# A change to a kernel

A Trainium2 kernel in raw Bass. Each change is traced through the code before it is run; then its result is given, and at the end why.

## The inputs

The reference program's inputs, by name, type and shape:

~~~text
L0_attn_x: float32 [8, 256, 128]
L0_attn_Wq: float32 [1024, 128]
L0_attn_Wk: float32 [1024, 128]
L0_attn_Wv: float32 [2048, 128]
L0_attn_Wb: float32 [16, 128]
L0_attn_Wa: float32 [16, 128]
L0_attn_A_log: float32 [16]
L0_attn_dt_bias: float32 [16]
L0_attn_Wo: float32 [128, 2048]
L0_attn_conv_q: float32 [1024, 4]
L0_attn_conv_k: float32 [1024, 4]
L0_attn_conv_v: float32 [2048, 4]
L0_ffn_weight: float32 [128, 128]
L1_attn_wq: float32 [128, 128]
L1_attn_wk: float32 [32, 128]
L1_attn_wv: float32 [32, 128]
L1_attn_wo: float32 [128, 128]
L1_ffn_Wr: float32 [8, 128]
L1_ffn_Wg: float32 [8, 512, 128]
L1_ffn_Wu: float32 [8, 512, 128]
L1_ffn_Wd: float32 [8, 128, 512]
~~~

## The kernel

This version passes the check below. Parts that the changes do not touch are left out, as marked.

~~~python
import concourse.bass as bass
from concourse import mybir
from contextlib import ExitStack
F32 = mybir.dt.float32
BF16 = mybir.dt.bfloat16
ALU = mybir.AluOpType
ACT = mybir.ActivationFunctionType
AX = mybir.AxisListType
NB, T, D = 8, 256, 128
H, DK, DV = 16, 64, 128
NE, DFF = 8, 512
NP = NB // 2
NT = 16
GH = 2
NG = H // GH
NJ = GH * 4
NN = NP * NG
RK = 10
LAG = 9
def flat(a):
    names = "abcde"[:len(a.shape) - 1]
    return a.rearrange("p " + " ".join(names) + " -> p (" + " ".join(names) + ")")
def program(nc, x_d, wqkv_d, conv_d, wab_d, gate_d, wo_d, sgn_d, awq_d, awk_d, awv_d, awo_d,
            wr_d, wg_d, wu_d, wd_d, acst_d, ident_d, bmask_d, emask_d, lmask_d, sel_d, reset_d, tri_d, out_d):
    with ExitStack() as ctx:
        def sb(name, shape, dt=F32):
            return ctx.enter_context(nc.sbuf_tensor(name, shape, dt))
        def sem(name):
            return ctx.enter_context(nc.semaphore(name))
        bank = [ctx.enter_context(nc.psum_tensor(f"bank{i}", [128, 512], F32)) for i in range(8)]
        X = sb("X", [128, NT, 128])
# ... lines 32 to 36 left out
        sel = sb("sel", [128, 8, 16])
# ... lines 38 to 42 left out
        WQ = sb("WQ", [128, 6144])
        wqkv = WQ[:, 0:4096]
        wo = WQ[:, 4096:6144].rearrange("p (h d) -> p h d", h=H)
        SM = sb("SM", [128, 5896])
# ... lines 47 to 52 left out
        G = [gt[:, k, :] for k in range(6)]
        KQ = sb("KQ", [128, RK, 2, 2, 256])
        AMt = sb("AM", [128, 3, GH, 2, 768])
        YF = sb("YF", [128, NJ, 128])
        YP = sb("YP", [128, NJ, 64])
        XP = sb("XP", [128, NJ, 64])
        SU = sb("SU", [128, 1056])
# ... lines 60 to 65 left out
        scratch = nc.dram_tensor("scratch", (4, 12, 32, 32), F32, kind="Internal").ap()
        PP = sb("PP", [128, NJ, 64])
        Vt = sb("V", [128, 4, GH, 4, 128])
        U = sb("U", [128, GH, 4, 128])
        ky = sb("ky", [128, 2, 2, 259])
        vy = sb("vy", [128, 2, 2, 259])
        kc = sb("kc", [128, 2, 512])
        vc = sb("vc", [128, 2, 512])
# ... lines 74 to 78 left out
        RR = sb("RR", [128, 2, 4, GH])
# ... lines 80 to 91 left out
        PT = [AMf[:, i * 512:(i + 1) * 512] for i in range(8)]
        HB = [AMf[:, 4096 + i * 512:4608 + i * 512] for i in range(8)]
        QT = AMf[:, 8192:9216].bitcast(BF16).rearrange("p (x m t) -> p x m t", x=2, m=4)
        YFf = flat(YF[:, :, :])
        KT = YFf[:, 0:256].bitcast(BF16).rearrange("p (x t) -> p x t", x=2)
        V9 = YFf[:, 256:328].rearrange("p (c g d) -> p c g d", c=2, g=4)
        MX = YFf[:, 336:368].rearrange("p (c x m g) -> p c x m g", c=2, x=2, m=4)
        MXf = YFf[:, 336:368]
        RC = YFf[:, 368:400].rearrange("p (c h) -> p c h", c=2)
        MXP = flat(U[:, :, :, :]).bitcast(BF16).rearrange("p (c x m n) -> p c x m n", c=2, x=2, m=4)
        CT = flat(YP[:, :, :])[:, 0:256].rearrange("p (c n) -> p c n", c=2)
        CTT = flat(YP[:, :, :])[:, 256:512]
# ... lines 104 to 106 left out
        RG = [et[:, 0, :], et[:, 1, :], qb[:, 0, :], qb[:, 1, :]]
        CMP = flat(XP[:, :, :])[:, 0:256].rearrange("p (t a b) -> p t a b", t=4, a=8)
        CM2 = flat(XP[:, :, :])[:, 256:512].rearrange("p (t a b) -> p t a b", t=4, a=8)
        LG = sb("LG", [128, 4, 8])
        SC = sb("SC", [128, 4, 8])
        S1 = sb("S1", [128, 4])
        CB = sb("CB", [128, 2, 4, 8])
# ... lines 114 to 121 left out
        s_kproj, s_kcopy, s_ktap, s_kconv, s_ktanh, s_kfin, s_ksq, s_ksel = (
            sem(f"s_k{n}") for n in ("proj", "copy", "tap", "conv", "tanh", "fin", "sq", "sel"))
        s_vproj, s_vcopy, s_vtap, s_vconv, s_vtanh, s_vfin, s_vtr, s_vV = (
            sem(f"s_v{n}") for n in ("proj", "copy", "tap", "conv", "tanh", "fin", "tr", "V"))
        s_gab, s_gd, s_ga, s_gn, s_gl, s_gs = (sem(f"s_g{n}") for n in ("ab", "d", "a", "n", "l", "s"))
# ... lines 127 to 138 left out
        s_de, s_dx, s_dv, s_dr, s_dc, s_et, s_ec, s_eo, s_ex = (
            sem(f"s_{n}") for n in ("de", "dx", "dv", "dr", "dc", "et", "ec", "eo", "ex"))
        s_rp, s_rd, s_re, s_cb = (sem(f"s_{n}") for n in ("rp", "rd", "re", "cb"))
        s_g, s_u, s_rg, s_h, s_dn, s_xe = (sem(f"s_{n}") for n in ("g", "u", "rg", "h", "dn", "xe"))
        def ct_of(t):
            return (1 - t % 2) * 8 + (t // 2) % 8
        def wide(b):
            return b[:, :].rearrange("p (j n) -> p j n", j=NJ)
        def mask(lv, q):
            return lmask[q, lv:lv + 1, :].to_broadcast([q.stop - q.start, NJ, 64])
        def N4(n):
            return AMt[:, n % 3].rearrange("p h b (c n) -> p (h b) c n", c=3)
        def OT(n):
            return Vt[:, n % 4].rearrange("p h t n -> p h (t n)")
        ALL = slice(0, 128)
        NORMS = [("l0", p, 4 * p, 4, xT[:, p % 3, :]) for p in range(NP)]
# ... lines 155 to 161 left out
        NI = {(a, i): k for k, (a, i, _, _, _) in enumerate(NORMS)}
        GROUPS = [(g, c) for g in range(4) for c in range(2)]
        BSTEPS = [(0, g, 0) for g in range(4)] + [(1, g, m0) for g in range(4) for m0 in (0, 2)]
        DSTEPS = [(g, c, t) for g in range(4) for c in range(2) for t in range(c + 1)]
        NS_SET = 13
        NSU = 29
        block = ctx.enter_context(nc.Block())
        @block.sync
        def _(e):
            e.dma_start(X[:, :, :], x_d.rearrange("b (c p) d -> p (b c) d", p=128)).then_inc(l_x, 16)
            e.dma_start(ident[:, :], ident_d).then_inc(l_id, 16)
            e.dma_start(wqkv, wqkv_d).then_inc(l_wq, 16)
            e.dma_start(conv[:, :, :], conv_d).then_inc(l_cv, 16)
            e.dma_start(wab[:, :], wab_d).then_inc(l_wab, 16)
            e.dma_start(gate[:, 0:2], gate_d).then_inc(l_gate, 16)
            e.dma_start(sel[:, :, :], sel_d).then_inc(l_sel, 16)
            e.dma_start(emask[:, :], emask_d).then_inc(l_em, 16)
            e.dma_start(bmask[:, :], bmask_d).then_inc(l_idp, 16)
# ... lines 180 to 184 left out
            e.wait_ge(s_set, NS_SET)
            def rows(n):
                p, g, sl = n // NG, n % NG, n % 2
                hs = slice(g * GH, g * GH + GH)
                e.wait_ge(s_gs, 10 * p + 10)
                if n >= 2:
                    e.wait_ge(s_ge, 6 * (n - 2) + 6)
                for k in range(3):
                    for r in range(3):
                        if k == 0:
                            e.dma_start(CRt[r:r + 1, sl, :, :], spl[hs, r, :]).then_inc(s_rows[sl], 16)
                        else:
                            e.dma_start(DRt[3 + r:4 + r, sl, :, :, k - 1, :],
                                        spl[hs, 3 * k + r, :].rearrange("h (b t) -> h b t", b=2)).then_inc(s_rows[sl], 16)
            def blocks(n):
                e.wait_ge(s_am, 6 * n + 6)
                if n:
                    e.wait_ge(s_bi, 64 * n)
                for a in range(4):
                    e.dma_start(scratch[a].rearrange("m r t -> r m t"),
                                N4(n)[32 * a:32 * a + 32, :, :, 32 * a:32 * a + 32].rearrange("r m c t -> r (m c) t")).then_inc(s_bo[a], 16)
                if n:
                    e.wait_ge(s_tt, n)
                for a in range(4):
                    e.wait_ge(s_bo[a], 16 * n + 16)
                    e.dma_start(SU[32 * a:32 * a + 8, 0:1024], scratch[a].rearrange("(m c) r t -> m c (r t)", c=3)[:, 0:2, :]).then_inc(s_bi, 16)
            for s in range(NN + LAG + 1):
                n8, n10 = s - LAG + 1, s - LAG - 1
                if 0 <= n10 < NN: blocks(n10)
                if 0 <= n8 < NN: rows(n8)
            e.wait_ge(s_gk, 6 * NN)
            e.dma_start(awqc, awq_d).then_inc(l_aw, 16)
            e.dma_start(awkc, awk_d).then_inc(l_aw, 16)
# ... lines 218 to 221 left out
            for i in range(4):
                e.dma_start(wg[:, 2 * i:2 * i + 2, :], wg_d[:, 2 * i:2 * i + 2, :]).then_inc(l_gu[2 * i], 16)
                e.dma_start(wu[:, 2 * i:2 * i + 2, :], wu_d[:, 2 * i:2 * i + 2, :]).then_inc(l_gu[2 * i + 1], 16)
            e.wait_ge(s_vproj, 2 * NN)
            e.dma_start(wd, wd_d).then_inc(l_wd, 16)
            for t in range(NT):
# ... lines 228 to 232 left out
        def _(e):
            def norm(key, b, free, value):
                i = NI[key]
                _, _, _, w, _ = NORMS[i]
                e.wait_ge(s_nxn, i + 1)
                e.wait_ge(free, value)
                if i:
                    e.wait_ge(s_nxT, i)
                for k in range(w):
                    ins = e.transpose(b[:, k * 128:(k + 1) * 128], xn[:, k, :], ident[:, :])
                ins.then_inc(s_ntr, 1)
            def kproj(t):
                m, p = t // 2, t // 16
                if t % 16 == 0:
                    e.wait_ge(s_nxT, p + 1)
                elif t % 16 == 10:
                    e.wait_ge(s_gd, 5 * p + 5)
                if t:
                    e.wait_ge(s_ktap, t)
                ct = ct_of(t)
                e.matmul(bank[0][:, :], wqkv[:, ct * 128:(ct + 1) * 128], xT[:, p % 3, :],
                         start=True, stop=True).then_inc(s_kproj, 1)
            def ksel(t):
                i8, kq, p = (t // 2) % 8, t % 2, t // 16
                rows = bank[7][32 + 32 * kq:48 + 32 * kq, :]
                if p and i8 == 0:
                    e.wait_ge(s_gn, 2 * p)
                e.wait_ge(s_ksq, t + 1)
                e.matmul(rows, sel[:, i8, :], kc[:, t % 2, :], start=i8 == 0, stop=i8 == 7).then_inc(s_ksel, 1)
            def gates(p):
                e.wait_ge(s_ktap, 16 * p + 10)
                e.matmul(bank[0][32:48, :], wab[:, 0:16], xT[:, p % 3, :], start=True, stop=True).then_inc(s_gab, 1)
                e.matmul(bank[0][64:80, :], wab[:, 16:32], xT[:, p % 3, :], start=True, stop=True).then_inc(s_gab, 1)
            def vproj(v):
                n, hh = v // 2, v % 2
                ct = 16 + v % 16
                if hh:
                    e.wait_ge(s_vtap, v)
                elif n:
                    e.wait_ge(s_vV, v)
                e.matmul(bank[1][:, :], wqkv[:, ct * 128:(ct + 1) * 128], xT[:, (n // NG) % 3, :],
                         start=True, stop=True).then_inc(s_vproj, 1)
            def vtr(v):
                n, hh = v // 2, v % 2
                if hh:
                    e.wait_ge(s_vV, v)
                else:
                    e.wait_ge(s_vtap, v + 2)
                e.wait_ge(s_vfin, v + 1)
                for k in range(4):
                    ins = e.transpose(bank[1][:, k * 128:(k + 1) * 128], vc[:, hh, k * 128:(k + 1) * 128], ident[:, :])
                ins.then_inc(s_vtr, 1)
            def gram(n, i):
# ... lines 286 to 289 left out
                CR, DR = CRt[:, sl], DRt[:, sl]
# ... lines 291 to 310 left out
            def block_of(n, j, q, a):
                return N4(n)[64 * q:64 * q + 64, j // 2, j % 2, a:a + 64]
            def fill(k):
                for _ in range(k):
                    e.matmul(bank[7][96:128, :], identb[:, 0:32], idle[:, :], start=True, stop=True)
# ... lines 316 to 342 left out
            def inv_c(n):
                e.wait_ge(s_id, n + 1)
                for j in range(NJ):
                    ins = e.matmul(bank[4][64:128, j * 64:j * 64 + 64], block_of(n, j, 0, 64), XP[0:64, j, :],
                                   start=True, stop=True)
                ins.then_inc(s_ic, 1)
            def inv_d(n):
                e.wait_ge(s_in, n + 1)
                for j in range(NJ):
                    ins = e.matmul(bank[5][0:64, j * 64:j * 64 + 64], PP[64:128, j, :], YP[64:128, j, :],
                                   start=True, stop=True)
                ins.then_inc(s_yfd, 1)
            def solve1(n):
                V = Vt[:, n % 4]
                if n:
                    e.wait_ge(s_r1, n)
                e.wait_ge(s_yfo, n + 1)
                e.wait_ge(s_yfc, 2 * n + 2)
                e.wait_ge(s_vV, 2 * n + 2)
                for k in range(2 * GH):
                    ins = e.matmul(bank[6][:, k * 128:(k + 1) * 128], YF[:, 2 * k, :], V[:, k // 2, 2 * (k % 2), :],
                                   start=True, stop=True)
                ins.then_inc(s_u1p, 1)
            def solve2(n):
                AM = AMt[:, n % 3]
                e.wait_ge(s_u1, n + 1)
                for k in range(2 * GH):
                    ins = e.matmul(bank[6][:, k * 128:(k + 1) * 128], AM[:, k // 2, k % 2, 128:256],
                                   U[:, k // 2, 2 * (k % 2), :], start=True, stop=True)
                ins.then_inc(s_v2p, 1)
            def solve3(n):
                V = Vt[:, n % 4]
                e.wait_ge(s_v2, n + 1)
                for k in range(2 * GH):
                    ins = e.matmul(bank[6][:, k * 128:(k + 1) * 128], YF[:, 2 * k + 1, :], V[:, k // 2, 2 * (k % 2) + 1, :],
                                   start=True, stop=True)
                ins.then_inc(s_u2p, 1)
            def out(n, hh):
                AM = AMt[:, n % 3]
# ... lines 382 to 392 left out
            def squares(n):
                e.wait_ge(s_ot, 2 * n + 2)
                for hh in range(GH):
                    for k in range(4):
                        ins = e.matmul(bank[6][:, k * GH + hh:k * GH + hh + 1], qb[:, hh, k * 128:(k + 1) * 128], cst[:, 0:1],
                                       start=True, stop=True)
                ins.then_inc(s_ms, 1)
            def wout(n, hh):
# ... lines 401 to 407 left out
                else:
                    e.wait_ge(s_x, 8 * n + 4)
                h = (n % NG) * GH + hh
                for k in range(4):
                    ins = e.matmul(bank[4][:, k * 128:(k + 1) * 128], OT(n)[:, hh, k * 128:(k + 1) * 128], wo[:, h, :],
                                   start=True, stop=True)
                ins.then_inc(s_wo, 1)
            e.wait_ge(l_id, 16)
            norm(("l0", 0), bank[0], l_x, 16)
            e.wait_ge(s_set, NS_SET)
            for w in (l_wq, l_sel, l_wab, l_wo):
                e.wait_ge(w, 16)
            for s in range(NN + LAG + 3):
                g, i, j, w = s - LAG, s - LAG - 1, s - LAG - 2, s - LAG - 3
                has_k, has_g, has_i, has_j, has_w = s < NN, 0 <= g < NN, 0 <= i < NN, 0 <= j < NN, w >= 0
                if has_k: kproj(2 * s)
                else: fill(4)
                if 0 < g <= NN: vtr(2 * g - 1)
                fill(2)
                if has_j: inv_a(j, 1)
                if has_g: gram(g, 0)
                fill(2)
                if has_j: inv_b(j, 1)
                if has_k: kproj(2 * s + 1)
                else: fill(4)
                if has_g: gram(g, 1)
# ... lines 434 to 463 left out
            def signed(p):
                norm(("sg", p), bank[5], s_nxT, NI["sg", p])
                if p:
                    signed_mm(p - 1)
            def signed_mm(p):
                if p == 0:
                    e.wait_ge(s_sgn, 1)
                else:
                    e.wait_ge(s_sgx, p)
                e.wait_ge(s_nxT, NI["sg", p] + 1)
                x = xT[:, (p + 1) % 3, :]
                for k in range(4):
                    ins = e.matmul(bank[4][:, k * 128:(k + 1) * 128], x[:, k * 128:(k + 1) * 128], sgn[:, :],
                                   start=True, stop=True)
                ins.then_inc(s_sgp, 1)
# ... lines 479 to 588 left out
            def router(p):
                x = xT[:, (p + 1) % 2, :]
                e.wait_ge(s_nxT, NI["ex", p] + 1)
                if p == 0:
                    e.wait_ge(s_sgx, NP)
                else:
                    e.wait_ge(s_xe, 32 * p)
                for k in range(4):
                    ins = e.matmul(bank[4][:, k * 8:k * 8 + 8], x[:, k * 128:(k + 1) * 128], wr, start=True, stop=True)
                ins.then_inc(s_rp, 1)
            def gu(p, ex, jj):
                x = xT[:, (p + 1) % 2, :]
                f = 32 * p + 4 * ex + jj
                if p == 0 and jj == 0 and ex % 2 == 0:
                    e.wait_ge(l_gu[ex], 16)
                    e.wait_ge(l_gu[ex + 1], 16)
                if f >= 2:
                    e.wait_ge(s_rg, f - 1)
                e.matmul(bank[f % 2][:, :], wg[:, ex, jj * 128:(jj + 1) * 128], x, start=True, stop=True).then_inc(s_g, 1)
                if f >= 2:
                    e.wait_ge(s_h, f - 1)
                e.matmul(bank[2 + f % 2][:, :], wu[:, ex, jj * 128:(jj + 1) * 128], x, start=True, stop=True).then_inc(s_u, 1)
# ... lines 611 to 648 left out
        def _(e):
            def norm(key):
                i = NI[key]
                _, _, _, w, home = NORMS[i]
                e.wait_ge(s_ntr, i + 1)
                return e.activation(home[:, 0:w * 128], norm_bank[key[0]][:, 0:w * 128], ACT.Copy).then_inc(s_nxT, 1)
            norm_bank = {"l0": bank[0], "sg": bank[5], "at": bank[5], "ex": bank[5]}
            def kcopy(t):
                e.wait_ge(s_kproj, t + 1)
                if t >= 2:
                    e.wait_ge(s_kfin, t - 1)
                    e.wait_ge(s_ksel, t - 1)
                e.activation(ky[:, t % 2, :, 3:259], bank[0][:, :].rearrange("p (b t) -> p b t", b=2), ACT.Copy).then_inc(s_kcopy, 1)
                e.activation(kc[:, t % 2, :], bank[0][:, :], ACT.Copy, scale=conv[:, ct_of(t), 3:4]).then_inc(s_ktap, 1)
            def ktanh(t):
                e.wait_ge(s_kconv, 3 * t + 3)
                e.activation(ky[:, t % 2, :, 3:259], kc[:, t % 2, :].rearrange("p (b t) -> p b t", b=2), ACT.Tanh).then_inc(s_ktanh, 1)
            def ksq(t):
                e.wait_ge(s_kfin, t + 1)
                e.activation(kc[:, t % 2, :].rearrange("p (b t) -> p b t", b=2), KQ[:, (t // 2) % RK, :, t % 2, :], ACT.Square).then_inc(s_ksq, 1)
            def vcopy(v):
                e.wait_ge(s_vproj, v + 1)
                if v >= 2:
                    e.wait_ge(s_vfin, v - 1)
                e.activation(vy[:, v % 2, :, 3:259], bank[1][:, :].rearrange("p (b t) -> p b t", b=2), ACT.Copy).then_inc(s_vcopy, 1)
                if v >= 2:
                    e.wait_ge(s_vtr, v - 1)
                e.activation(vc[:, v % 2, :], bank[1][:, :], ACT.Copy, scale=conv[:, 16 + v % 16, 3:4]).then_inc(s_vtap, 1)
            def vtanh(v):
                e.wait_ge(s_vconv, 3 * v + 3)
                e.activation(vy[:, v % 2, :, 3:259], vc[:, v % 2, :].rearrange("p (b t) -> p b t", b=2), ACT.Tanh).then_inc(s_vtanh, 1)
            def vV(v):
                n, hh = v // 2, v % 2
                e.wait_ge(s_vtr, v + 1)
                if n >= 4:
                    e.wait_ge(s_wo, 2 * (n - 4) + 2)
                e.activation(Vt[:, n % 4, hh, :, :], bank[1][:, :].rearrange("p (t n) -> p t n", t=4), ACT.Copy).then_inc(s_vV, 1)
            def gates(p):
                a = 6 * p
                e.wait_ge(s_gab, 2 * p + 2)
                e.activation(G[3], bank[0][64:80, :], ACT.Abs).then_inc(s_ga, 1)
                e.wait_ge(s_gd, 5 * p + 1)
                e.activation(G[1], G[0], ACT.Abs).then_inc(s_ga, 1)
                e.wait_ge(s_ga, a + 1)
                e.activation(G[3], G[3], ACT.Exp, scale=-1.0).then_inc(s_ga, 1)
                e.wait_ge(s_ga, a + 2)
                e.activation(G[1], G[1], ACT.Exp, scale=-1.0).then_inc(s_ga, 1)
                e.wait_ge(s_ga, a + 3)
                e.activation(G[3], G[3], ACT.Ln, bias=cst[32:48, 0:1]).then_inc(s_ga, 1)
                e.wait_ge(s_ga, a + 4)
                e.activation(G[1], G[1], ACT.Ln, bias=cst[32:48, 0:1]).then_inc(s_ga, 1)
            def lengths1(p):
                e.wait_ge(s_gn, 2 * p + 1)
                e.activation(G[4], G[4], ACT.Ln).then_inc(s_gl, 1)
                e.wait_ge(s_gn, 2 * p + 2)
                e.activation(G[5], G[5], ACT.Ln).then_inc(s_gl, 1)
            def lengths2(p):
                if p:
                    e.wait_ge(s_rows[0], 144 * 4 * p)
                    e.wait_ge(s_rows[1], 144 * 4 * p)
                for k, r in enumerate((0, 1, 5)):
                    e.wait_ge(s_gs, 10 * p + (2, 4, 4)[k])
                    e.activation(spl[:, 3 * k, :], G[r], ACT.Copy).then_inc(s_gl, 1)
            def lengths3(p):
                for k, r in enumerate((0, 1, 5)):
                    e.wait_ge(s_gs, 10 * p + 5 + k)
                    e.activation(spl[:, 3 * k + 1, :], G[r], ACT.Copy).then_inc(s_gl, 1)
            def exp(n, i):
                q = 6 * n + i
                e.wait_ge(s_ge, q + 1)
                if q >= 2:
                    e.wait_ge(s_am, q - 1)
                e.activation(et[:, q % 2, :], bank[2][:, :], ACT.Exp).then_inc(s_exp, 1)
            def inv_yf(n):
                e.wait_ge(s_iy, 2 * n + 2)
                if n:
                    e.wait_ge(s_u2p, n)
                e.activation(YF[0:64, :, 0:64], YP[0:64], ACT.Copy).then_inc(s_yfc, 1)
                e.activation(YF[64:128, :, 64:128], YP[64:128], ACT.Copy).then_inc(s_yfc, 1)
            def inv_o(n):
                e.wait_ge(s_yfd, n + 1)
                if n:
                    e.wait_ge(s_u2p, n)
                e.activation(YF[0:64, :, 64:128], wide(bank[5])[0:64], ACT.Copy).then_inc(s_yfo, 1)
            def u1(n):
                e.wait_ge(s_u1p, n + 1)
                if n:
                    e.wait_ge(s_o, 2 * n)
                e.activation(U[:, :, 0:4:2, :], bank[6][:, :].rearrange("p (h b n) -> p h b n", h=GH, b=2), ACT.Copy).then_inc(s_u1, 1)
            def u2(n):
                e.wait_ge(s_u2p, n + 1)
                e.activation(U[:, :, 1:4:2, :], bank[6][:, :].rearrange("p (h b n) -> p h b n", h=GH, b=2), ACT.Copy).then_inc(s_u2, 1)
            def ot(n, hh):
                e.wait_ge(s_o, 2 * n + hh + 1)
                if n:
                    e.wait_ge(s_ms, n)
                e.activation(qb[:, hh, :], bank[6][:, :], ACT.Square).then_inc(s_osq, 1)
                e.activation(OT(n)[:, hh, :], bank[6][:, :], ACT.Copy).then_inc(s_ot, 1)
            e.wait_ge(l_gate, 16)
            e.activation(gate[:, 2:3], gate[:, 0:1], ACT.Exp).then_inc(s_gexp, 1)
            norm(("l0", 0))
            e.wait_ge(s_set, NS_SET)
            for s in range(NN + LAG + 3):
                g, i, j, w = s - LAG, s - LAG - 1, s - LAG - 2, s - LAG - 3
                has_k, has_g, has_i, has_j, has_w = s < NN, 0 <= g < NN, 0 <= i < NN, 0 <= j < NN, w >= 0
                has_l, p = s % NG == 0 and 0 < s <= NN, s // NG - 1
                if has_k: kcopy(2 * s)
                if has_l: lengths1(p)
                if 0 < g <= NN: vV(2 * g - 1)
                if has_g: exp(g, 0)
                if has_k: kcopy(2 * s + 1)
                if has_j: inv_yf(j)
                if has_l: lengths2(p)
                if has_g: exp(g, 1)
                if has_k: ktanh(2 * s)
# ... lines 764 to 787 left out
            def split1(j, i):
                f = 5 * j + i
                if i == 0:
                    e.wait_ge(s_akb, j + 1)
                else:
                    e.wait_ge(s_aq, 4 * j + i)
                if f >= 2:
                    e.wait_ge(s_ad, f - 1)
                src = kb if i == 0 else bank[6 + (i - 1) % 2][:, :]
                e.activation(ab[f % 2].bitcast(BF16)[:, 0:512], src, ACT.Copy).then_inc(s_a1, 1)
            def split2(j, i):
                f = 5 * j + i
                e.wait_ge(s_ay, f + 1)
                e.activation(ab[f % 2].bitcast(BF16)[:, 512:1024], yb[f % 2], ACT.Copy).then_inc(s_a2, 1)
            def prob(j, a):
                f = 12 * j + a
                e.wait_ge(s_de, f + 1)
                if f >= 8:
                    e.wait_ge(s_dv, (f - 8) // 3 + 1)
                e.activation(PT[f % 8], bank[6 + a % 2][:, :], ACT.Exp, scale=8.0 ** -0.5).then_inc(s_dx, 1)
            def att(j, i):
# ... lines 809 to 821 left out
                elif i == 38:
                    e.wait_ge(s_et, j + 1)
                    e.activation(CTT, bank[5][:, 0:256], ACT.Copy).then_inc(s_ec, 1)
            def relu(p, ex, jj):
                f = 32 * p + 4 * ex + jj
                e.wait_ge(s_g, f + 1)
                if f >= 4:
                    e.wait_ge(s_h, f - 3)
                e.activation(RG[f % 4], bank[f % 2][:, :], ACT.Relu).then_inc(s_rg, 1)
# ... lines 831 to 846 left out
        def _(e):
            def norm(key):
                i = NI[key]
                _, _, t0, w, _ = NORMS[i]
                s = st[:, i % 2, :]
                st6, mv, rs = (s[:, o:o + k * 4].rearrange("p (k w) -> p k w", k=4) for o, k in ((0, 6), (24, 2), (32, 2)))
                for k in range(w):
                    ins = e.bn_stats(st6[:, k, :], X[:, t0 + k, :])
                ins.then_inc(s_nst, 1)
                e.wait_ge(s_nst, i + 1)
                for k in range(w):
                    ins = e.bn_aggr(mv[:, k, :], st6[:, k, :])
                ins.then_inc(s_nag, 1)
                e.wait_ge(s_nag, i + 1)
                e.tensor_scalar(rs[:, 0:w, 0], mv[:, 0:w, 1], 1e-5, None, ALU.add).then_inc(s_nvar, 1)
            def norm2(key):
                i = NI[key]
                _, _, t0, w, _ = NORMS[i]
                s = st[:, i % 2, :]
                mv, rs = (s[:, o:o + k * 4].rearrange("p (k w) -> p k w", k=4) for o, k in ((24, 2), (32, 2)))
                e.wait_ge(s_nrs, i + 1)
                if i:
                    e.wait_ge(s_ntr, i)
                for k in range(w):
                    ins = e.tensor_scalar(xn[:, k, :], X[:, t0 + k, :], mv[:, k, 0:1], rs[:, k, 0:1], ALU.subtract, ALU.mult)
                ins.then_inc(s_nxn, 1)
            def conv3(c, y, ct, s_c, v):
                for k in range(3):
                    if k:
                        e.wait_ge(s_c, 3 * v + k)
                    e.scalar_tensor_tensor(c, y[:, :, k:k + 256], conv[:, ct, k:k + 1], c, ALU.mult, ALU.add).then_inc(s_c, 1)
            def k2(t):
                return kc[:, t % 2, :].rearrange("p (b t) -> p b t", b=2)
            def v2(v):
                return vc[:, v % 2, :].rearrange("p (b t) -> p b t", b=2)
            def kconv(t):
                e.wait_ge(s_kcopy, t + 1)
                e.wait_ge(s_ktap, t + 1)
                conv3(k2(t), ky[:, t % 2], ct_of(t), s_kconv, t)
            def kfin(t):
                m = t // 2
                e.wait_ge(s_ktanh, t + 1)
                if m >= RK:
                    e.wait_ge(s_gk, 6 * (m - RK) + 6)
                e.scalar_tensor_tensor(KQ[:, m % RK, :, t % 2, :], ky[:, t % 2, :, 3:259], 1.0, k2(t), ALU.add, ALU.mult).then_inc(s_kfin, 1)
            def vconv(v):
                e.wait_ge(s_vcopy, v + 1)
                e.wait_ge(s_vtap, v + 1)
                conv3(v2(v), vy[:, v % 2], 16 + v % 16, s_vconv, v)
            def vfin(v):
                e.wait_ge(s_vtanh, v + 1)
                e.scalar_tensor_tensor(v2(v), vy[:, v % 2, :, 3:259], 1.0, v2(v), ALU.add, ALU.mult).then_inc(s_vfin, 1)
            def gates1(p):
                e.wait_ge(s_gab, 2 * p + 1)
                e.tensor_scalar(G[0], bank[0][32:48, :], gate[:, 1:2], None, ALU.add).then_inc(s_gd, 1)
            def gates2(p):
                a, d = 6 * p, 5 * p
                e.wait_ge(s_ga, 6 * p + 6)
                e.scalar_tensor_tensor(G[1], G[0], 0.0, G[1], ALU.max, ALU.add).then_inc(s_gd, 1)
                e.wait_ge(s_gd, d + 2)
                e.tensor_scalar(G[1], G[1], gate[:, 3:4], None, ALU.mult).then_inc(s_gd, 1)
                e.scalar_tensor_tensor(G[3], bank[0][64:80, :], 0.0, G[3], ALU.min, ALU.subtract).then_inc(s_gd, 1)
                e.wait_ge(s_gd, d + 3)
                e.tensor_tensor_scan(G[2], reset, G[1], 0.0, ALU.mult, ALU.add).then_inc(s_gd, 1)
            def lengths1(p):
                e.wait_ge(s_ksel, 16 * p + 16)
                e.tensor_scalar(G[4], bank[7][32:48, :], 1e-12, None, ALU.max).then_inc(s_gn, 1)
                e.tensor_scalar(G[5], bank[7][64:80, :], 1e-12, None, ALU.max).then_inc(s_gn, 1)
            def lengths2(p):
                d, l = 10 * p, 8 * p
                e.wait_ge(s_gl, l + 1)
                e.scalar_tensor_tensor(G[1], G[4], -0.5, G[2], ALU.mult, ALU.add).then_inc(s_gs, 1)
                e.scalar_tensor_tensor(G[0], G[4], -0.5, G[2], ALU.mult, ALU.subtract).then_inc(s_gs, 1)
                e.wait_ge(s_gs, d + 1)
                e.wait_ge(s_gl, l + 2)
                e.scalar_tensor_tensor(G[5], G[5], -0.5, G[2], ALU.mult, ALU.add).then_inc(s_gs, 1)
                e.scalar_tensor_tensor(G[1], G[3], 0.6931471805599453, G[1], ALU.add, ALU.add).then_inc(s_gs, 1)
            def lengths3(p):
                l = 8 * p
                for k, r in enumerate((0, 1, 5)):
                    e.wait_ge(s_gl, l + 3 + k)
                    e.tensor_tensor(G[r], G[r], spl[:, 3 * k, :], ALU.subtract).then_inc(s_gs, 1)
            def lengths4(p):
                l = 8 * p
                for k, r in enumerate((0, 1, 5)):
                    e.wait_ge(s_gl, l + 6 + k)
                    e.tensor_tensor(spl[:, 3 * k + 2, :], G[r], spl[:, 3 * k + 1, :], ALU.subtract).then_inc(s_gs, 1)
            def am(n, i):
                q = 6 * n + i
                hh, part = i // 3, i % 3
                AM = AMt[:, n % 3]
# ... lines 938 to 947 left out
            def inv_0(n):
# ... lines 949 to 952 left out
                TT = flat(PP[:, :, :]).rearrange("p (t m) -> p t m", t=16)
# ... lines 954 to 961 left out
            def inv_p(n, lv):
                e.wait_ge(s_ia, 2 * n + lv + 1)
                e.tensor_tensor(PP[:, :, :], wide(bank[4]), mask(lv, ALL), ALU.mult).then_inc(s_ip, 1)
            def inv_y(n, lv):
                e.wait_ge(s_ib, 2 * n + lv + 1)
                e.tensor_tensor(YP[:, :, :], YP[:, :, :], wide(bank[5]), ALU.subtract).then_inc(s_iy, 1)
                if lv == 0:
                    e.wait_ge(s_iy, 2 * n + 1)
                    e.transpose(XP[:, :, :], YP[:, :, :]).then_inc(s_ix, 1)
                else:
                    e.tensor_tensor(XP[0:64], XP[0:64], wide(bank[4])[0:64], ALU.subtract).then_inc(s_id, 1)
            def inv_n(n):
                e.wait_ge(s_ic, n + 1)
                e.tensor_scalar(PP[64:128], wide(bank[4])[64:128], -1.0, None, ALU.mult).then_inc(s_in, 1)
            def solve2(n):
                V = Vt[:, n % 4]
                e.wait_ge(s_v2p, n + 1)
                e.tensor_tensor(V[:, :, 1:4:2, :], V[:, :, 1:4:2, :], bank[6][:, :].rearrange("p (h b n) -> p h b n", h=GH, b=2),
                                ALU.subtract).then_inc(s_v2, 1)
            def rms(n):
                e.wait_ge(s_ms, n + 1)
                if n:
                    e.wait_ge(s_r2, n)
                e.tensor_scalar(RR[:, 0, :, :], bank[6][:, 0:4 * GH].rearrange("p (t h) -> p t h", t=4), 1.0 / 128, 1e-6,
                                ALU.mult, ALU.add).then_inc(s_r1, 1)
            def wout(n, hh):
                p, f = n // NG, 2 * n + hh
                e.wait_ge(s_wo, f + 1)
                if hh == 0:
                    e.wait_ge(s_r2, n + 1)
                for k in range(4):
                    t = 4 * p + k
                    if f:
                        e.wait_ge(s_x, 4 * (f - 1) + k + 1)
                    e.scalar_tensor_tensor(X[:, t, :], bank[4][:, k * 128:(k + 1) * 128], RR[:, 1, k, hh:hh + 1], X[:, t, :],
                                           ALU.mult, ALU.add).then_inc(s_x, 1)
# ... lines 998 to 1000 left out
            norm(("l0", 0))
            e.memset(ky[:, :, :, 0:3], 0.0).then_inc(s_set, 1)
            e.memset(vy[:, :, :, 0:3], 0.0).then_inc(s_set, 1)
            e.wait_ge(l_id, 16)
# ... lines 1005 to 1014 left out
            e.memset(DRt[:, :, :, :, :, :], 1.0).then_inc(s_set, 1)
            e.wait_ge(s_gexp, 1)
            e.tensor_scalar(gate[:, 3:4], gate[:, 2:3], -1.0, None, ALU.mult).then_inc(s_set, 1)
            e.wait_ge(s_set, NS_SET)
            for w in (l_idp, l_lm, l_rs):
                e.wait_ge(w, 16)
            for s in range(NN + LAG + 3):
                g, i, j, w = s - LAG, s - LAG - 1, s - LAG - 2, s - LAG - 3
                has_k, has_g, has_i, has_j, has_w = s < NN, 0 <= g < NN, 0 <= i < NN, 0 <= j < NN, w >= 0
                has_l, p = s % NG == 0 and 0 < s <= NN, s // NG - 1
                has_n = s % NG == NG - 1 and s + 1 < NN
                if has_l: lengths1(p)
                if 0 < g <= NN: vfin(2 * g - 1)
                if has_j: inv_p(j, 1)
                if has_k: kconv(2 * s)
                if has_l: lengths2(p)
                if has_g: am(g, 0)
                if has_j: inv_y(j, 1)
# ... lines 1033 to 1057 left out
            def signed(p):
                e.wait_ge(s_sgp, p + 1)
                e.tensor_tensor(X[:, 4 * p:4 * p + 4, :], X[:, 4 * p:4 * p + 4, :], bank[4][:, :].rearrange("p (t n) -> p t n", t=4),
                                ALU.add).then_inc(s_sgx, 1)
            e.wait_ge(s_x, 8 * NN)
            for p in range(NP):
                norm(("sg", p))
# ... lines 1065 to 1083 left out
            def split1(j, i):
                f = 5 * j + i
                c = 2 if i == 0 else 0
                src = kb if i == 0 else bank[6 + (i - 1) % 2][:, :]
                e.wait_ge(s_a1, f + 1)
                e.scalar_tensor_tensor(yb[f % 2], ab[f % 2].bitcast(BF16)[:, 0:512], acst[:, c:c + 1], src, ALU.mult, ALU.add).then_inc(s_ay, 1)
            def split2(j, i):
                f = 5 * j + i
                c = 2 if i == 0 else 0
                if i == 0:
                    dst = KT.rearrange("p x t -> p (x t)")
                else:
                    r = i - 1
                    dst = QT[:, r // 2, 2 * (r % 2):2 * (r % 2) + 2, :].rearrange("p m t -> p (m t)")
                e.wait_ge(s_a2, f + 1)
                e.scalar_tensor_tensor(dst, ab[f % 2].bitcast(BF16)[:, 512:1024], acst[:, c + 1:c + 2], yb[f % 2],
                                       ALU.mult, ALU.add).then_inc(s_ad, 1)
            def top(j):
# ... lines 1102 to 1108 left out
                e.wait_ge(s_cm, c3 + 1)
                e.tensor_tensor(mx3, mx3, to(0), ALU.subtract).then_inc(s_one, 1)
                e.wait_ge(s_one, 2 + 2 * j + 2)
                e.tensor_copy(to(1), mx3).then_inc(s_cm, 1)
                e.wait_ge(s_cm, c3 + 2)
                e.tensor_tensor(to(2), mx3, to(1), ALU.subtract).then_inc(s_cm, 1)
            def context(j, g):
                f = 4 * j + g
                b4 = bank[5][:, 0:72].rearrange("p (c m d) -> p c m d", c=2, m=4)
                e.wait_ge(s_dv, f + 1)
                e.reciprocal(RC[:, :, 4 * g:4 * g + 4], b4[:, :, :, 8]).then_inc(s_dr, 1)
                if j and g == 0:
                    e.wait_ge(s_et, j)
                e.wait_ge(s_dr, f + 1)
                for c in range(2):
                    ins = e.tensor_tensor(CT[:, c, 32 * g:32 * g + 32].rearrange("p (m d) -> p m d", m=4), b4[:, c, :, 0:8],
                                          RC[:, c, 4 * g:4 * g + 4].unsqueeze(2).to_broadcast([128, 4, 8]), ALU.mult)
                ins.then_inc(s_dc, 1)
# ... lines 1127 to 1160 left out
            def router(p):
                a = 11 * p
                C = CB[:, p % 2]
                e.wait_ge(s_rp, p + 1)
                e.tensor_copy(LG[:, :, :], bank[4][:, 0:32].rearrange("p (t e) -> p t e", t=4)).then_inc(s_rd, 1)
                e.wait_ge(s_rd, a + 1)
                e.tensor_reduce(S1[:, :], LG[:, :, :], AX.X, ALU.max).then_inc(s_rd, 1)
                e.wait_ge(s_rd, a + 2)
                e.tensor_tensor(LG[:, :, :], LG[:, :, :], S1[:, :].unsqueeze(2).to_broadcast([128, 4, 8]), ALU.subtract).then_inc(s_rd, 1)
            def router2(p):
                a, r = 11 * p, 10 * p
                C = CB[:, p % 2]
# ... lines 1173 to 1202 left out
            def hidden(p, ex, jj):
                f = 32 * p + 4 * ex + jj
                e.wait_ge(s_rg, f + 1)
                e.wait_ge(s_u, f + 1)
                if f >= 8:
                    e.wait_ge(s_dn, (f - 8) // 4 + 1)
                e.tensor_tensor(HB[f % 8], bank[2 + f % 2][:, :], RG[f % 4], ALU.mult).then_inc(s_h, 1)
            def down(p, ex):
                d = 8 * p + ex
                e.wait_ge(s_dn, d + 1)
                e.wait_ge(s_cb, 4 * p + 4)
                for k in range(4):
                    t = 4 * p + k
                    if ex:
                        e.wait_ge(s_xe, 4 * (d - 1) + k + 1)
                    e.scalar_tensor_tensor(X[:, t, :], bank[4][:, k * 128:(k + 1) * 128], CB[:, p % 2, k, ex:ex + 1], X[:, t, :],
                                           ALU.mult, ALU.add).then_inc(s_xe, 1)
# ... lines 1220 to 1246 left out
        def _(e):
            def norm(key):
                i = NI[key]
                _, _, _, w, _ = NORMS[i]
                rs = st[:, i % 2, 32:40].rearrange("p (k w) -> p k w", k=4)
                e.wait_ge(s_nvar, i + 1)
                if i:
                    e.wait_ge(s_nrs, i)
                e.tensor_tensor(rs[:, 0:w, 0], rs[:, 0:w, 0], nh[:, 0:w], ALU.pow).then_inc(s_nrs, 1)
            e.wait_ge(s_set, 2)
            norm(("l0", 0))
            e.wait_ge(s_set, NS_SET)
            def substitute(n):
                c = NSU * n
                e.wait_ge(s_bi, 64 * n + 64)
                if n:
                    e.wait_ge(s_su, c)
                e.memset(diag, -1.0).then_inc(s_su, 1)
                for k in range(14, 0, -1):
                    c += 1
                    e.wait_ge(s_su, c)
                    e.tensor_tensor(tmp[:, :, 0:k, 0:15 - k], sub[:, :, 0:k, k:k + 1].to_broadcast([128, 2, k, 15 - k]),
                                    sub[:, :, k:k + 1, k + 1:16].to_broadcast([128, 2, k, 15 - k]), ALU.mult).then_inc(s_su, 1)
                    c += 1
                    e.wait_ge(s_su, c)
                    e.tensor_tensor(sub[:, :, 0:k, k + 1:16], sub[:, :, 0:k, k + 1:16], tmp[:, :, 0:k, 0:15 - k],
                                    ALU.subtract).then_inc(s_su, 1)
            for s in range(NN + LAG + 3):
                i, w = s - LAG - 1, s - LAG - 3
                if 0 <= i < NN: substitute(i)
                if w >= 0:
                    e.wait_ge(s_r1, w + 1)
                    if w:
                        e.wait_ge(s_x, 8 * w)
                    e.tensor_tensor(RR[:, 1, :, :], RR[:, 0, :, :], nh[:, :].rearrange("p (t h) -> p t h", t=4), ALU.pow).then_inc(s_r2, 1)
                if s % NG == NG - 1 and s + 1 < NN:
                    if i >= 0:
                        e.wait_ge(s_su, NSU * (i + 1))
                    if w >= 0:
                        e.wait_ge(s_r2, w + 1)
                    norm(("l0", s // NG + 1))
            e.wait_ge(s_r2, NN)
            for p in range(NP):
                norm(("sg", p))
            for key in [k[:2] for k in NORMS[2 * NP:]]:
                norm(key)
def kernel(**inputs):
# ... lines 1294 to 1325 left out
    sel = np.zeros((128, 8, 16), f4)
# ... lines 1327 to 1352 left out
    args = [nc.dram_tensor(k, v.shape, _mybir.dt.from_np(v.dtype), kind="ExternalInput").ap() for k, v in arrays.items()]
    out = nc.dram_tensor("out_0_dram", (NB, T, D), _mybir.dt.float32, kind="ExternalOutput").ap()
# ... lines 1355 to 1358 left out
~~~

## The check

Each version is built for the chip and then run in the instruction-level simulator with its race detector on. The run must end, and the outputs must be finite and agree with the reference within bounds. A version can fail by a data race, a semaphore race, a deadlock, NaN or inf, wrong values, a read of memory that it has not written, or a refusal by the build. The simulator fills memory that was never written with NaN and refuses most reads of bytes that still belong to an earlier tile. The race detector takes semaphore waits and drains, with what follows from them, as order. Queue order serves between TensorE's matmuls and transposes, except in the row-tile case below; on another engine it does not order a compute instruction's write after an earlier compute instruction's read, whatever the distance. It also counts as data races, when nothing orders them, two engines on one PSUM bank and 32-partition quadrant, reads included; two matmuls from different row tiles of one tiling mode into one bank and quadrant; and two Pool instructions in which different Q7 cores both read or both write the same 16 partitions, the cores being counted from each operand's start partition. A wait on an engine's compute instruction covers its earlier compute instructions. Most reads of SBUF or PSUM bytes last written under another tensor's name are refused, padding included.

## Change 1, to the kernel above

~~~diff
--- before.py
+++ after.py
@@ -142,6 +142,8 @@
         s_g, s_u, s_rg, s_h, s_dn, s_xe = (sem(f"s_{n}") for n in ("g", "u", "rg", "h", "dn", "xe"))
         def ct_of(t):
             return (1 - t % 2) * 8 + (t // 2) % 8
+        def squares_of(t):
+            return vc[:, t % 2, :] if t < NK0 else kc[:, t % 2, :]
         def wide(b):
             return b[:, :].rearrange("p (j n) -> p j n", j=NJ)
         def mask(lv, q):
@@ -165,6 +167,7 @@
         DSTEPS = [(g, c, t) for g in range(4) for c in range(2) for t in range(c + 1)]
         NS_SET = 13
         NSU = 29
+        NK0 = 2 * LAG
         block = ctx.enter_context(nc.Block())
         @block.sync
         def _(e):
@@ -208,7 +211,7 @@
                 for a in range(4):
                     e.wait_ge(s_bo[a], 16 * n + 16)
                     e.dma_start(SU[32 * a:32 * a + 8, 0:1024], scratch[a].rearrange("(m c) r t -> m c (r t)", c=3)[:, 0:2, :]).then_inc(s_bi, 16)
-            for s in range(NN + LAG + 1):
+            for s in range(LAG - 1, NN + LAG + 1):
                 n8, n10 = s - LAG + 1, s - LAG - 1
                 if 0 <= n10 < NN: blocks(n10)
                 if 0 <= n8 < NN: rows(n8)
@@ -246,7 +249,7 @@
                 if t % 16 == 0:
                     e.wait_ge(s_nxT, p + 1)
                 elif t % 16 == 10:
-                    e.wait_ge(s_gd, 5 * p + 5)
+                    e.wait_ge(s_gd, 6 * p + 2)
                 if t:
                     e.wait_ge(s_ktap, t)
                 ct = ct_of(t)
@@ -258,7 +261,7 @@
                 if p and i8 == 0:
                     e.wait_ge(s_gn, 2 * p)
                 e.wait_ge(s_ksq, t + 1)
-                e.matmul(rows, sel[:, i8, :], kc[:, t % 2, :], start=i8 == 0, stop=i8 == 7).then_inc(s_ksel, 1)
+                e.matmul(rows, sel[:, i8, :], squares_of(t), start=i8 == 0, stop=i8 == 7).then_inc(s_ksel, 1)
             def gates(p):
                 e.wait_ge(s_ktap, 16 * p + 10)
                 e.matmul(bank[0][32:48, :], wab[:, 0:16], xT[:, p % 3, :], start=True, stop=True).then_inc(s_gab, 1)
@@ -417,7 +420,18 @@
             e.wait_ge(s_set, NS_SET)
             for w in (l_wq, l_sel, l_wab, l_wo):
                 e.wait_ge(w, 16)
-            for s in range(NN + LAG + 3):
+            for t in range(NK0):
+                if t == 10:
+                    gates(0)
+                kproj(t)
+                if t >= 2:
+                    ksel(t - 2)
+                fill(3)
+                if t == 2 * NG - 1:
+                    norm(("l0", 1), bank[0], s_ktap, 2 * NG)
+            ksel(NK0 - 2)
+            ksel(NK0 - 1)
+            for s in range(LAG, NN + LAG + 3):
                 g, i, j, w = s - LAG, s - LAG - 1, s - LAG - 2, s - LAG - 3
                 has_k, has_g, has_i, has_j, has_w = s < NN, 0 <= g < NN, 0 <= i < NN, 0 <= j < NN, w >= 0
                 if has_k: kproj(2 * s)
@@ -657,15 +671,18 @@
                 e.wait_ge(s_kproj, t + 1)
                 if t >= 2:
                     e.wait_ge(s_kfin, t - 1)
+                e.activation(ky[:, t % 2, :, 3:259], bank[0][:, :].rearrange("p (b t) -> p b t", b=2), ACT.Copy).then_inc(s_kcopy, 1)
+                if t >= NK0:
                     e.wait_ge(s_ksel, t - 1)
-                e.activation(ky[:, t % 2, :, 3:259], bank[0][:, :].rearrange("p (b t) -> p b t", b=2), ACT.Copy).then_inc(s_kcopy, 1)
                 e.activation(kc[:, t % 2, :], bank[0][:, :], ACT.Copy, scale=conv[:, ct_of(t), 3:4]).then_inc(s_ktap, 1)
             def ktanh(t):
                 e.wait_ge(s_kconv, 3 * t + 3)
                 e.activation(ky[:, t % 2, :, 3:259], kc[:, t % 2, :].rearrange("p (b t) -> p b t", b=2), ACT.Tanh).then_inc(s_ktanh, 1)
             def ksq(t):
                 e.wait_ge(s_kfin, t + 1)
-                e.activation(kc[:, t % 2, :].rearrange("p (b t) -> p b t", b=2), KQ[:, (t // 2) % RK, :, t % 2, :], ACT.Square).then_inc(s_ksq, 1)
+                if 2 <= t < NK0:
+                    e.wait_ge(s_ksel, t - 1)
+                e.activation(squares_of(t).rearrange("p (b t) -> p b t", b=2), KQ[:, (t // 2) % RK, :, t % 2, :], ACT.Square).then_inc(s_ksq, 1)
             def vcopy(v):
                 e.wait_ge(s_vproj, v + 1)
                 if v >= 2:
@@ -673,6 +690,8 @@
                 e.activation(vy[:, v % 2, :, 3:259], bank[1][:, :].rearrange("p (b t) -> p b t", b=2), ACT.Copy).then_inc(s_vcopy, 1)
                 if v >= 2:
                     e.wait_ge(s_vtr, v - 1)
+                else:
+                    e.wait_ge(s_ksel, NK0)
                 e.activation(vc[:, v % 2, :], bank[1][:, :], ACT.Copy, scale=conv[:, 16 + v % 16, 3:4]).then_inc(s_vtap, 1)
             def vtanh(v):
                 e.wait_ge(s_vconv, 3 * v + 3)
@@ -685,9 +704,8 @@
                 e.activation(Vt[:, n % 4, hh, :, :], bank[1][:, :].rearrange("p (t n) -> p t n", t=4), ACT.Copy).then_inc(s_vV, 1)
             def gates(p):
                 a = 6 * p
-                e.wait_ge(s_gab, 2 * p + 2)
-                e.activation(G[3], bank[0][64:80, :], ACT.Abs).then_inc(s_ga, 1)
-                e.wait_ge(s_gd, 5 * p + 1)
+                e.wait_ge(s_gd, 6 * p + 2)
+                e.activation(G[3], G[4], ACT.Abs).then_inc(s_ga, 1)
                 e.activation(G[1], G[0], ACT.Abs).then_inc(s_ga, 1)
                 e.wait_ge(s_ga, a + 1)
                 e.activation(G[3], G[3], ACT.Exp, scale=-1.0).then_inc(s_ga, 1)
@@ -748,7 +766,21 @@
             e.activation(gate[:, 2:3], gate[:, 0:1], ACT.Exp).then_inc(s_gexp, 1)
             norm(("l0", 0))
             e.wait_ge(s_set, NS_SET)
-            for s in range(NN + LAG + 3):
+            for t in range(NK0):
+                kcopy(t)
+                if t:
+                    ktanh(t - 1)
+                    ksq(t - 1)
+                if t == 11:
+                    gates(0)
+                if t == 2 * NG - 1:
+                    norm(("l0", 1))
+            ktanh(NK0 - 1)
+            ksq(NK0 - 1)
+            lengths1(0)
+            lengths2(0)
+            lengths3(0)
+            for s in range(LAG, NN + LAG + 3):
                 g, i, j, w = s - LAG, s - LAG - 1, s - LAG - 2, s - LAG - 3
                 has_k, has_g, has_i, has_j, has_w = s < NN, 0 <= g < NN, 0 <= i < NN, 0 <= j < NN, w >= 0
                 has_l, p = s % NG == 0 and 0 < s <= NN, s // NG - 1
@@ -897,16 +929,17 @@
                 e.wait_ge(s_vtanh, v + 1)
                 e.scalar_tensor_tensor(v2(v), vy[:, v % 2, :, 3:259], 1.0, v2(v), ALU.add, ALU.mult).then_inc(s_vfin, 1)
             def gates1(p):
-                e.wait_ge(s_gab, 2 * p + 1)
+                e.wait_ge(s_gab, 2 * p + 2)
                 e.tensor_scalar(G[0], bank[0][32:48, :], gate[:, 1:2], None, ALU.add).then_inc(s_gd, 1)
+                e.tensor_copy(G[4], bank[0][64:80, :]).then_inc(s_gd, 1)
             def gates2(p):
-                a, d = 6 * p, 5 * p
+                a, d = 6 * p, 6 * p
                 e.wait_ge(s_ga, 6 * p + 6)
                 e.scalar_tensor_tensor(G[1], G[0], 0.0, G[1], ALU.max, ALU.add).then_inc(s_gd, 1)
-                e.wait_ge(s_gd, d + 2)
+                e.wait_ge(s_gd, d + 3)
                 e.tensor_scalar(G[1], G[1], gate[:, 3:4], None, ALU.mult).then_inc(s_gd, 1)
-                e.scalar_tensor_tensor(G[3], bank[0][64:80, :], 0.0, G[3], ALU.min, ALU.subtract).then_inc(s_gd, 1)
-                e.wait_ge(s_gd, d + 3)
+                e.scalar_tensor_tensor(G[3], G[4], 0.0, G[3], ALU.min, ALU.subtract).then_inc(s_gd, 1)
+                e.wait_ge(s_gd, d + 4)
                 e.tensor_tensor_scan(G[2], reset, G[1], 0.0, ALU.mult, ALU.add).then_inc(s_gd, 1)
             def lengths1(p):
                 e.wait_ge(s_ksel, 16 * p + 16)
@@ -1018,7 +1051,24 @@
             e.wait_ge(s_set, NS_SET)
             for w in (l_idp, l_lm, l_rs):
                 e.wait_ge(w, 16)
-            for s in range(NN + LAG + 3):
+            for t in range(NK0):
+                if t == 10:
+                    gates1(0)
+                kconv(t)
+                if t:
+                    kfin(t - 1)
+                if t == 9:
+                    norm(("l0", 1))
+                if t == 11:
+                    norm2(("l0", 1))
+                if t == 14:
+                    gates2(0)
+            kfin(NK0 - 1)
+            lengths1(0)
+            lengths2(0)
+            lengths3(0)
+            lengths4(0)
+            for s in range(LAG, NN + LAG + 3):
                 g, i, j, w = s - LAG, s - LAG - 1, s - LAG - 2, s - LAG - 3
                 has_k, has_g, has_i, has_j, has_w = s < NN, 0 <= g < NN, 0 <= i < NN, 0 <= j < NN, w >= 0
                 has_l, p = s % NG == 0 and 0 < s <= NN, s // NG - 1
@@ -1271,7 +1321,8 @@
                     e.wait_ge(s_su, c)
                     e.tensor_tensor(sub[:, :, 0:k, k + 1:16], sub[:, :, 0:k, k + 1:16], tmp[:, :, 0:k, 0:15 - k],
                                     ALU.subtract).then_inc(s_su, 1)
-            for s in range(NN + LAG + 3):
+            norm(("l0", 1))
+            for s in range(LAG, NN + LAG + 3):
                 i, w = s - LAG - 1, s - LAG - 3
                 if 0 <= i < NN: substitute(i)
                 if w >= 0:
~~~

### Trace

1. Hunks, in order.
 - `squares_of(t)`: `vc[:, t % 2, :]` for t < NK0, else `kc`; `NK0 = 2 * LAG` = 18.
 - Sync loop starts at s = 8.
 - `kproj` at t%16==10 waits `s_gd` 6p+2; `ksel` reads `squares_of(t)`.
 - PE prologue t = 0..17, with `gates(0)`, `norm(("l0", 1))`, `fill(3)`; main loop from s = 9.
 - ACT `kcopy`: the `s_ksel` wait moves behind the `ky` write and applies only for t >= 18. `ksq` gets a wait and a new target. `vcopy` waits `s_ksel` 18 for v < 2.
 - ACT `gates` reads G[4], not bank 0, and waits `s_gd` 6p+2.
 - ACT prologue; DVE `gates1` copies bank0[64:80] to G[4]; `gates2` is renumbered to 6 counts per p.
 - DVE prologue; Pool runs `norm(("l0", 1))` before a loop from 9.

2. Does skipping s = 0..8 lose work? NG = 8, NN = 32. The old steps covered t = 0..17, `has_l` at s = 8 (p = 0) and `has_n` at s = 7 (norm 1); the prologues contain these. The next `has_l` is s = 16 and the next `has_n` s = 15. Sync at s = 8 gives n8 = 0, so `rows(0)` remains; n10 is negative there. Work guarded by g starts at s = 9.

3. Are the square and select of t = 17 issued again by the main loop? The ACT loop body is printed from its top down to `ktanh(2 * s)`, past `kcopy(2 * s + 1)`. The old `kcopy(2s+1)` waited `s_ksel` 2s, so `ksq(2s-1)` had to be issued in step s-1. ACT thus starts step 9 with t = 18, as the prologue leaves it. The PE lines that hold `ksel` are left out; no guess is made about them.

4. Prologue steady state, t = 5. PE `kproj(5)` waits `s_ktap` 5 (`kcopy(4)`), then `ksel(3)` waits `s_ksq` 4. ACT `kcopy(5)` waits `s_kproj` 6 and `s_kfin` 4, `ktanh(4)` waits `s_kconv` 15, and `ksq(4)` waits `s_kfin` 5 and `s_ksel` 3. DVE runs `kconv(5)`, then `kfin(4)`. `kfin(4)` needs `ktanh(4)`, which follows `kcopy(5)` and `kconv(4)`; on DVE `kcopy(5)` needs only `kfin(3)`, queued ahead of `kconv(5)`. `ksel(2)` belongs to PE trip 4. No cycle. First trip: `kcopy(0)` waits `s_kproj` 1 alone.

5. Is `kc[t % 2]` free when `ktap` overwrites it without a select wait? Its users for t-2 are conv3, `ktanh` and `kfin`. `kfin(t-2)` waits `s_ktanh`, and ACT waits `s_kfin` t-1, which covers all three. `ksq(t-2)` now writes `vc`. At t = 18 the select waited for is 16; at t = 20, `s_ksel` 19 covers `ksel(18)`, which reads `kc[:, 0]`. `ky` has only DVE readers and ACT itself, all behind `s_kfin`.

6. Who owns `vc`? `ksq(t)` writes it before `ksel(t)` reads, by `s_ksq` t+1. The reuse by `ksq(t)` is behind `s_ksel` t-1, which is `ksel(t-2)`. `vcopy(0)` and `vcopy(1)` wait `s_ksel` 18 before writing `vc`, so the selects of 16 and 17 have finished. The bytes read are under the name `vc` throughout, at [128, 512] as before.

7. Gates at t = 10. PE waits `s_ktap` 10, writes bank 0 quadrants 1 and 2, and `s_gab` reaches 2. DVE `gates1(0)` stands before `kconv(10)` and needs only that; `s_gd` becomes 2. `kproj(10)` waits 2. Does anything still read bank 0 from the gates? ACT `Abs` reads `G[4]`, and `gates2` reads `G[4]`; neither touches the bank. ACT `kcopy(9)` finished before the gate matmuls through `s_ktap`.

8. Counts: `gates1` gives d+1 and d+2; `gates2` gives d+3 (G[1]), d+4 (scaled G[1]), d+5 (G[3]), d+6 (scan). The waits d+3 and d+4 precede the readers of G[1]. Six per p agrees with 6p+2. `s_ga` still counts six.

9. G[4] has a new life; is it safe at both ends? RAW: ACT waits `s_gd` 6p+2, and DVE `gates2` gets it through `s_ga` 6p+6. At the far end, `lengths1(p)` writes G[4] after the `gates2` read on the same DVE queue. Queue order alone would not do. It waits `s_ksel` 16p+16; `ksel(15)` waits `ksq(15)`, which waits `kfin(15)`, issued at t = 16, after `gates2(0)` at t = 14. A wait on that covers the earlier read. The ACT `Abs` read is covered by `s_ga`.

10. For p = 1, `gates1` overwrites G[4] after `lengths2(0)` read it. ACT's first `spl` copy waits `s_gs` 2, and DVE `lengths3(0)` waits `s_gl` 3, which orders both readers. G[3] is rewritten by ACT after `s_gd` 8, an increment later on DVE than the old readers. The copy is PSUM to SBUF on DVE, fp32, one PSUM input: legal per the Trainium skill's PSUM page.

11. Norm 1: DVE statistics after t = 9 give `s_nvar` 2; Pool waits that, having passed `s_set`, and gives `s_nrs` 2; DVE `norm2` after t = 11 also waits `s_ntr` 1. PE after t = 15 waits `s_nxn` 2 and `s_ktap` 16, then transposes into bank 0. ACT after t = 15 waits `s_ntr` 2 and copies to `xT` slot 1. `kproj(16)` waits `s_nxT` 2. The chain runs forward and bank 0 has one user at a time.

12. The end of the prologue: PE trip 17 issues `ksel(15)`, then `ksel(16)` waits `s_gn` 2. DVE reaches `lengths1(0)` after `kfin(17)`, which needs `ktanh(17)`. ACT gets there after `ksq(16)`, waiting `s_ksel` 15, and `ksel(14)` is at PE trip 16. `ksq(17)` waits `s_ksel` 16, already issued. Nothing ahead of `lengths1(0)` needs `ksel(16)`. Then `s_gl` and `s_gs` interleave: 1, 2 / 1..4 / 3..5 / 5..7 / 6..8 / 8..10. It completes, and `rows(0)` sees `s_gs` 10. DVE `gates2(0)` waits `s_ga` 6, and ACT issues those at t = 11 without needing later DVE work.

13. Bank 7: `fill` writes quadrant 3, selects write quadrants 1 and 2. The skill's PSUM page says `first_mm` clears only the quadrants written, so the sums survive. `ksel(16)` starts anew only after `s_gn` 2, when DVE has read both quadrants. KQ slots 0..8 are used in the prologue, below RK = 10, so no `s_gk` wait arises there.

14. No fault was found. The riskiest new access is the borrowed `vc` pair, closed by `e.wait_ge(s_ksel, NK0)` in `vcopy`; next is G[4], closed by the `s_ksel` wait in `lengths1`. The left-out main-loop placements of `ksel` and the gates hold the remaining doubt. The forecast is a pass.

Verdict before the run: it passes the check (chance of passing: 87 in 100).

### Result

The version passed the check. It also gave the right result on a Trainium2 chip.

## Why change 1 passed

A near version deadlocked:

~~~text
DeadlockException: Deadlock detected!
simulate(): machine quiescent with 17 timeline(s) still parked — deadlock:
  core 0 I-1029: parked on SemWait { wait: SyncWait { sync_type: semaphore, id: 153, ant_name: Some("s_gd"), wait_mode: sem_ge_imm, wait_value: Some(2), wait_reg: None }, receive_overhead_ns: 12 }
  core 0 I-11071: parked on SemWait { wait: SyncWait { sync_type: semaphore, id: 136, ant_name: Some("s_kproj"), wait_mode: sem_ge_imm, wait_value: Some(11), wait_reg: None }, receive_overhead_ns: 4 }
[cut]
~~~

From that version to this one:

~~~diff
--- before.py
+++ after.py
@@ -1053,4 +1053,6 @@
                 e.wait_ge(w, 16)
             for t in range(NK0):
+                if t == 10:
+                    gates1(0)
                 kconv(t)
                 if t:
@@ -1058,6 +1060,4 @@
                 if t == 9:
                     norm(("l0", 1))
-                if t == 10:
-                    gates1(0)
                 if t == 11:
                     norm2(("l0", 1))
~~~

The easiest place to break is the first crossing of t = 10 in the new prologue. PE issues `gates(0)` into bank 0, then `kproj(10)` waits `e.wait_ge(s_gd, 6 * p + 2)`, which is 2, before it overwrites that bank. Both increments come from `gates1(0)` on DVE, which needs only `s_gab` 2. In this version `gates1(0)` stands ahead of `kconv(t)` at t = 10, so it runs and releases PE.

The near version placed it after `kconv(10)`. That call waits `s_kcopy` 11, from `kcopy(10)`, which waits `s_kproj` 11, from `kproj(10)`, which waits `s_gd` 2: a closed ring through DVE, ACT and PE. The message shows two of these waits, `s_gd` at 2 and `s_kproj` at 11. It names no engine: the first is likely PE's, since ACT would already be held at `kcopy(10)`, and the second is likely ACT's. DVE's own wait is not in the printed part.

The rule comes from the code: each queue runs its waits in program order, so the increment must be issued ahead of anything that depends on the waiter. The borrowed squares buffer is held separately by `e.wait_ge(s_ksel, NK0)` in `vcopy`, and G[4] by the `s_ksel` wait in `lengths1`.

The trace in hindsight. The forecast was right. Step 7 decided it: "DVE `gates1(0)` stands before `kconv(10)` and needs only that", with `kproj(10)` waiting 2. It did not write out the ring that the opposite order closes, and step 14 ranked the borrowed `vc` first, though the near run shows that `gates1(0)` placed after `kconv(10)` deadlocks. Step 3 placed `ksq` from the printed ACT lines and the old `kcopy` wait, and left open where `ksel` continues, since its PE loop lines are left out; step 14 kept that doubt and the later gates open. The simulator pass settles both for the simulator, and the separate chip run gave the right result there.

To carry over. When a software-pipelined loop is split into a prologue and a helper is placed by hand, check that the helper releasing a producer's wait is issued ahead of any call on its own queue that needs that producer's next result.
